# A change to a kernel

A Trainium2 kernel in raw Bass for eight cores. Each change is traced through the code before it is run; then its result is given, and at the end why.

## The inputs

From the reference program:

~~~python
kernel_name = 'mk_recurrent_d1_jaxref_1024_a8fac0'
~~~

The reference program's inputs, by name, type and shape, before any split over the cores:

~~~text
L0_attn_hidden_states: float32 [16, 2048, 1024]
L0_attn_x0_mu: float32 [1024]
L0_attn_x0_w: float32 [160, 1024]
L0_attn_x2_w: float32 [1024, 160]
L0_attn_x_bias: float32 [5, 1024]
L0_attn_r_w: float32 [512, 1024]
L0_attn_w_w1: float32 [64, 1024]
L0_attn_w_w2: float32 [512, 64]
L0_attn_w_b2: float32 [512]
L0_attn_k_w: float32 [512, 1024]
L0_attn_v_w: float32 [1024, 1024]
L0_attn_g_w: float32 [1024, 1024]
L0_attn_bonus: float32 [4, 128]
L0_attn_gn_w: float32 [1024]
L0_attn_gn_b: float32 [1024]
L0_attn_o_w: float32 [1024, 1024]
L0_ffn_w_gate: int32 [3072, 1024]
L0_ffn_w_up: int32 [3072, 1024]
L0_ffn_w_down: int32 [1024, 3072]
~~~

## The kernel

This version passes the check below. Parts that the changes do not touch are left out, as marked.

~~~python
import numpy as np
import concourse.bass as bass
import concourse.mybir as mybir
from concourse.bass_utils import run_bass_kernel_spmd
F32 = mybir.dt.float32
BF16 = mybir.dt.bfloat16
I32 = mybir.dt.int32
U8 = mybir.dt.uint8
AF = mybir.ActivationFunctionType
ALU = mybir.AluOpType
AX = mybir.AxisListType
B, L, D = 16, 2048, 1024
NCORES = 8
SPC = B // NCORES
T = 512
NMT = L // T
NST = T // 128
TH = T // 2
NC = D // 128
KD, VD, NH, DK, DV, CH = 512, 1024, 4, 128, 256, 32
GLR, LR, HHID = 64, 32, 3072
NHC = HHID // 128
EPS = 1e-5
INV127 = 1.0 / 127.0
NCH = T // CH
W33 = NCH * 33
def host_consts():
    t = np.arange(128)
    sel = np.tile((t[:, None] < t[None, :]).astype(np.uint8), (1, NH))
    ident = np.zeros((128, 64), np.int32)
    ident[t, t // 2] = np.where(t % 2, 0x3F800000, 0x3F80)
    return {"c_ident": ident, "c_sel": sel}
IR, IW, IK, IV, IG = 0, 1, 2, 3, 4
X0_ORDER = [IR, IK, IV, IG, IW]
def host_weights(inp):
    d = {}
    def lhsT_tiles(w):
        o, i = w.shape
        return np.ascontiguousarray(w.T.reshape(i // 128, 128, o).transpose(1, 0, 2))
    def halves(w):
        return np.stack([lhsT_tiles(w[0:512]), lhsT_tiles(w[512:1024])])
# ... lines 42 to 67 left out
    wd = np.asarray(inp["L0_ffn_w_down"])
    gu = np.stack([wg.reshape(NHC, 128, NC, 128).transpose(0, 3, 2, 1),
                   wu.reshape(NHC, 128, NC, 128).transpose(0, 3, 2, 1)], axis=2)
    d["w_gu"] = np.ascontiguousarray(gu)
    d["w_fd"] = np.ascontiguousarray(
        wd.T.reshape(NHC, 128, 2, 512).transpose(2, 1, 0, 3))
    return d
WSHAPES = {
# ... lines 76 to 82 left out
    "w_x0mu": ([128, NC], F32),
    "w_gu": ([NHC, 128, 2, NC, 128], I32), "w_fd": ([2, 128, NHC, 512], I32),
    "c_ident": ([128, 64], I32), "c_sel": ([128, NH * 128], U8),
}
N_MT = SPC * NMT
LAST = N_MT - 1
NGU = 6
RING = ["r", "k", "v0", "v1", "g0", "g1", "o0", "o1"]
LAST_CAST_GU = [3 if h < 4 else 2 + (h + h // 4) % 4 for h in range(NHC)]
LAST_CAST_RING = [3, 3, 3, 3, 4, 4, 1, 1]
LAST_CAST_WD = [[0, 0, 0, 0], [0, 0, 0, 0]]
LAST_CAST = 5
MIX_POS = {IW: 0, IR: 1, IK: 2, IV: 3, IG: 4}
XIN_SLOT = {IW: 0, IR: 1, IK: 0, IV: 1, IG: 0}
def tally(uses):
    casts = plain = kept = 0
    for i, last in uses:
        if i <= last:
            casts += 1
            kept += i == last
        else:
            plain += 1
    return casts, plain, kept
def gu_counts(it, hc):
    return tally([(i, LAST_CAST_GU[h]) for i in range(it + 1)
                  for h in range(hc % NGU, NHC, NGU) if (i, h) <= (it, hc)])
def ring_counts(it, j):
    return tally([(i, LAST_CAST_RING[h]) for i in range(it + 1)
                  for h in range(j % 4, 8, 4) if (i, h) <= (it, j)])
def wd_counts(it, half, g):
    return tally([(i, LAST_CAST_WD[h][g]) for i in range(it + 1)
                  for h in range(2) if (i, h) <= (it, half)])
def build_program():
    nc = bass.Bass("TRN2", target_bir_lowering=False,
                   dynamic_dma_scratch_size=8192)
    x_d = nc.dram_tensor("x", [SPC, L, D], F32, kind="ExternalInput").ap()
    out_d = nc.dram_tensor("out", [SPC, L, D], F32, kind="ExternalOutput").ap()
    wdr = {n: nc.dram_tensor(n, shp, dt, kind="ExternalInput").ap()
           for n, (shp, dt) in WSHAPES.items()}
    kept_gu = nc.dram_tensor("kept_gu", [NHC, 128, 2, NC, 128], BF16).ap()
    kept_ring = nc.dram_tensor("kept_ring", [8, 128, NC, 512], BF16).ap()
    kept_wd = nc.dram_tensor("kept_wd", [2, 4, 128, 6, 512], BF16).ap()
    ring_src = [wdr["w_r"], wdr["w_k"], wdr["w_v"][0], wdr["w_v"][1],
                wdr["w_g"][0], wdr["w_g"][1], wdr["w_o"][0], wdr["w_o"][1]]
    A = nc.alloc_sbuf_tensor
# ... lines 128 to 140 left out
    sb_smask = A("sb_smask", [128, W33], BF16)
    sb_wd = A("sb_wd", [128, NHC, 512], BF16)
    sb_gu = A("sb_gu", [128, NGU, 2, NC, 128], BF16)
    sb_hall = A("sb_hall", [128, NHC, T], BF16)
    sb_xnT = A("sb_xnT", [128, NC, T], BF16)
    sb_dT = A("sb_dT", [128, NC, T], BF16)
    sb_xin = A("sb_xin", [128, 2, NC, T], BF16)
    sb_v = A("sb_v", [128, NST, VD], BF16)
    sb_gate = A("sb_gate", [128, NST, VD], BF16)
    sb_q = A("sb_q", [128, NH, T], BF16)
# ... lines 151 to 161 left out
    sb_ogT = A("sb_ogT", [128, NC, 128], BF16)
# ... lines 163 to 181 left out
    xnt = [dT_f[:, 3072:4096], sb_x5[:].rearrange("p s t -> p (s t)")]
# ... lines 183 to 205 left out
    PB = [nc.alloc_psum_tensor("PB%d" % i, [128, 512], F32) for i in range(8)]
    GB = [PB[0], PB[2]]
    UB = [PB[1], PB[3]]
    PM = PB[4:8]
# ... lines 210 to 216 left out
    def S(name):
        if name not in sems:
            sems[name] = nc.alloc_semaphore(name)
        return sems[name]
# ... lines 221 to 234 left out
    (a_stat, a_x5, a_silu, a_h1, a_q, a_k, a_we, a_exE, a_exI, a_exS, a_dd,
     a_v, a_g, a_D, a_ksT, a_ogT) = (S("a_" + n) for n in (
         "stat", "x5", "silu", "h1", "q", "k", "we", "exE", "exI", "exS", "dd",
         "v", "g", "D", "ksT", "ogT"))
    (v_init, v_xnt, v_xnT, v_xin0, v_mx, v_xin, v_h, v_qk, v_dg, v_scan, v_suf,
     v_fac, v_S, v_o, v_sel, v_bn, v_og, v_sg, v_out) = (
         S("v_" + n) for n in (
             "init", "xnt", "xnT", "xin0", "mx", "xin", "h", "qk", "dg", "scan",
             "suf", "fac", "S", "o", "sel", "bn", "og", "sg", "out"))
    (t_xn, t_gu, t_x0, t_mx, t_w1, t_r, t_k, t_w2, t_dg, t_v, t_g, t_mt, t_ks,
     t_o, t_ow, t_wd, t_D, t_og, t_O) = (S("t_" + n) for n in (
         "xn", "gu", "x0", "mx", "w1", "r", "k", "w2", "dg", "v", "g", "mt",
         "ks", "o", "ow", "wd", "D", "og", "O"))
    p_ln, p_gn, p_mean, p_msq, p_var, p_ve = (
        S("p_" + n) for n in ("ln", "gn", "mean", "msq", "var", "ve"))
    d_rep = {n: S("d_rep%d" % n) for n in (IR, IK, IV, IG)}
    d_xp = [S("d_xp0"), S("d_xp1")]
    p_init, v_lbn = S("p_init"), S("v_lbn")
    d_sel, v_ones, t_gnb, a_gnb, a_wx = (S("d_sel"), S("v_ones"), S("t_gnb"), S("a_gnb"), S("a_wx"))
    with nc.Block() as pre:
        first_x = d_x + d_xp
        all_sems = [s_ for s_ in sems.values() if s_ not in first_x + [d_id]]
        n_sp = len(all_sems) // 10
        @pre.sync
        def _(e):
            for j in range(NST):
                e.sem_clear(first_x[j])
                e.dma_start(x_first[j], x_d[0, j * 128:(j + 1) * 128, :]
                            ).then_inc(first_x[j], 16)
            for s_ in all_sems[:n_sp]:
                e.sem_clear(s_)
        @pre.gpsimd
        def _(e):
            for s_ in all_sems[n_sp::4]:
                e.sem_clear(s_)
        @pre.scalar
        def _(e):
            e.sem_clear(d_id)
            e.dma_start(sb_id[:].bitcast(I32), wdr["c_ident"]).then_inc(d_id, 16)
            for s_ in all_sems[n_sp + 1::4]:
                e.sem_clear(s_)
        @pre.vector
        def _(e):
            for s_ in all_sems[n_sp + 2::4]:
                e.sem_clear(s_)
        @pre.tensor
        def _(e):
            for s_ in all_sems[n_sp + 3::4]:
                e.sem_clear(s_)
    def tok(it, t):
        s, m = divmod(it, NMT)
        return s, slice(m * T + t * 128, m * T + (t + 1) * 128)
    def out_banks(it, t):
        return PB[2:4] if it == LAST and t == 2 else P_o
    def d_unit(u):
        return (u % 4, u // 4)
    def sync_program(e):
        def load_x(it, j):
            n = 4 * it + j
            s, ts = tok(it, j)
            if j < 2:
                e.wait_ge(t_v, 8 * it)
            else:
                e.wait_ge(v_xnt, n - 1)
            e.dma_start(x_ln[j % 2], x_d[s, ts, :]).then_inc(d_x[j % 2], 16)
        def load_res(it, t):
            s, ts = tok(it, t)
            if t < 2:
                e.wait_ge(t_g, 8 * (it + 1))
            else:
                e.wait_ge(t_D, 8 * it + 5)
            e.dma_start(res[t], x_d[s, ts, :]).then_inc(d_res[t], 16)
        def store_out(it, t):
            s, ts = tok(it, t)
            e.wait_ge(v_out, 4 * it + t + 1)
            if it == LAST and t == 3:
                e.dma_start(out_d[s, ts, 0:512], res[t][:, 0:512]
                            ).then_inc(d_out[t], 16)
                e.wait_ge(v_out, 4 * it + t + 2)
                e.dma_start(out_d[s, ts, 512:1024], res[t][:, 512:1024]
                            ).then_inc(d_out[t], 16)
                return
            e.dma_start(out_d[s, ts, :], res[t]).then_inc(d_out[t], 16)
        def replicate_x5(it, n):
            if n == IG:
                e.wait_ge(t_mx, 10 * it + 2 * MIX_POS[IR] + 2)
            else:
                e.wait_ge(a_x5, it + 1)
            for j in range(4):
                e.dma_start(x5_rep[n][32 * j:32 * j + 32, :], x5_src[n]
                            ).then_inc(d_rep[n], 16)
        def keep_gu(it, hc):
            if it != LAST_CAST_GU[hc]:
                return
            e.wait_ge(d_gu[hc % NGU], 16 * gu_counts(it, hc)[0])
            e.dma_start(kept_gu[hc], sb_gu[:, hc % NGU]
                        ).then_inc(k_gu[hc % NGU], 16)
        def keep_ring(it, j):
            if it != LAST_CAST_RING[j]:
                return
            e.wait_ge(d_ring[j % 4], 32 * ring_counts(it, j)[0])
            e.dma_start(kept_ring[j], sb_ring[:, j % 4]
                        ).then_inc(k_ring[j % 4], 16)
        def keep_wd(it, half, g):
            if it != LAST_CAST_WD[half][g]:
                return
            e.wait_ge(d_wd[g], 32 * wd_counts(it, half, g)[0])
            e.dma_start(kept_wd[half, g], sb_wd[:, 6 * g:6 * g + 6, :]
                        ).then_inc(k_wd[g], 16)
        e.dma_start(sb_sel[:], wdr["c_sel"]).then_inc(d_sel, 16)
        for it in range(N_MT):
            nxt = it + 1 < N_MT
            keep_gu(it, 4)
            keep_gu(it, 5)
            replicate_x5(it, IR)
            replicate_x5(it, IK)
            replicate_x5(it, IV)
            for hc in range(6, 9):
                keep_gu(it, hc)
            replicate_x5(it, IG)
            keep_gu(it, 9)
            keep_ring(it, 2)
            for hc in range(10, 13):
                keep_gu(it, hc)
            keep_ring(it, 3)
            for hc in range(13, 17):
                keep_gu(it, hc)
            keep_ring(it, 4)
            for hc in range(17, 22):
                keep_gu(it, hc)
            if nxt:
                load_x(it + 1, 0)
                load_x(it + 1, 1)
            keep_ring(it, 5)
            keep_gu(it, 22)
            keep_gu(it, 23)
            load_res(it, 0)
            load_res(it, 1)
            if nxt:
                load_x(it + 1, 2)
            for g in range(4):
                keep_wd(it, 0, g)
            if nxt:
                load_x(it + 1, 3)
            keep_ring(it, 6)
            keep_ring(it, 7)
            if nxt:
                for hc in range(4):
                    keep_gu(it + 1, hc)
            load_res(it, 2)
            load_res(it, 3)
            store_out(it, 0)
            for g in range(4):
                keep_wd(it, 1, g)
            store_out(it, 1)
            if nxt:
                keep_ring(it + 1, 0)
                keep_ring(it + 1, 1)
            store_out(it, 2)
            store_out(it, 3)
        for t in range(NST):
            e.wait_ge(d_out[t], 16 * (N_MT + t // 3))
    def pool_program(e):
        def cast_gu(it, hc):
            if it > LAST_CAST_GU[hc]:
                return
            n = it * NHC + hc
            sl = hc % NGU
            if n >= NGU:
                e.wait_ge(t_gu, n - NGU + 1)
                kept = gu_counts(*divmod(n - NGU, NHC))[2]
                if kept:
                    e.wait_ge(k_gu[sl], 16 * kept)
            e.dma_start(sb_gu[:, sl], wdr["w_gu"][hc],
                        max_dma_last_dim=8192).then_inc(d_gu[sl], 16)
        def cast_ring(it, j, p):
# ... lines 411 to 419 left out
            elif j < 4 and it:
                e.wait_ge(t_O, 4 * it)
            elif j == 4:
                e.wait_ge(t_r, it + 1)
# ... lines 424 to 453 left out
        def ln_rstd(it, j):
# ... lines 455 to 466 left out
            e.wait_ge(a_stat, stats)
            e.wait_ge(v_xnt, n - 3)
            e.tensor_scalar(out=lr[:, 0:1], in0=st[:, 0:1], scalar1=1.0 / D,
                            scalar2=None, op0=ALU.mult)
# ... lines 471 to 482 left out
        def gn_rstd(it, t):
            n = 4 * it + t
            e.wait_ge(v_bn, n + 1)
            if n:
                e.wait_ge(v_og, n)
            e.tensor_scalar(out=sb_ve[:], in0=sb_mv[:, :, 1], scalar1=EPS,
                            scalar2=None, op0=ALU.add).then_inc(p_ve, 1)
            e.wait_ge(p_ve, n + 1)
            e.tensor_tensor(out=sb_rs[:], in0=sb_ve[:], in1=sb_mh[:],
                            op=ALU.pow).then_inc(p_gn, 1)
# ... lines 493 to 544 left out
        for it in range(N_MT):
# ... lines 546 to 582 left out
    def scalar_program(e):
        def load_gu(it, hc):
            if it >= N_MT or it <= LAST_CAST_GU[hc]:
                return
            sl = hc % NGU
            kept = gu_counts(it, hc)[2]
            if it <= LAST_CAST + 1:
                e.wait_ge(k_gu[sl], 16 * kept)
            e.dma_start(sb_gu[:, sl], kept_gu[hc]).then_inc(l_gu[sl], 16)
        def load_ring(it, j):
            if it >= N_MT or it <= LAST_CAST_RING[j]:
                return
            sl = j % 4
            kept = ring_counts(it, j)[2]
            if it <= LAST_CAST + 1:
                e.wait_ge(k_ring[sl], 16 * kept)
            e.dma_start(sb_ring[:, sl], kept_ring[j]).then_inc(l_ring[sl], 16)
        def load_wd(it, half, g):
            if it >= N_MT or it <= LAST_CAST_WD[half][g]:
                return
            k = 2 * it + half
            if g < 3:
                e.wait_ge(t_wd, 3 * (k - 1) + g + 1)
            if it <= LAST_CAST + 1:
                e.wait_ge(k_wd[g], 16 * wd_counts(it, half, g)[2])
            e.dma_start(sb_wd[:, 6 * g:6 * g + 6, :], kept_wd[half, g]
                        ).then_inc(l_wd[g], 16)
        def ln_stat(it, j):
            n = 4 * it + j
            src = x_ln[j % 2]
            e.wait_ge(d_x[j % 2], 16 * (n // 2))
            e.wait_ge(p_ln, n - 3)
            e.wait_ge(v_h, NHC * it)
            e.drain()
            e.activation(out=junk, in_=src, func=AF.Copy,
                         bias=0.0, scale=1.0, accum_out=sb_ls[:, j, 0:1])
            e.drain()
            e.activation(out=junk, in_=src, func=AF.Square,
                         accum_out=sb_ls[:, j, 1:2]).then_inc(a_stat, 1)
        def silu_gu(it, hc):
            p = hc % 2
            n = it * NHC + hc
            e.wait_ge(t_gu, n + 1)
            if n >= 2:
                e.wait_ge(v_h, n - 1)
            e.activation(out=sb_scr[:, p, :], in_=GB[p][:], func=AF.Silu,
                         bias=0.0, scale=INV127).then_inc(a_silu, 1)
            load_gu(*divmod(n + NGU, NHC))
        def silu_down(it, u):
            t, half = d_unit(u)
            e.wait_ge(t_D, 8 * it + u + 1)
            if u == 0 and it:
                e.wait_ge(v_sg, 4 * it)
            e.activation(out=gff[:, t * D + half * 512:t * D + half * 512 + 512],
                         in_=PB[u % 2][:], func=AF.Silu, bias=0.0, scale=INV127
                         ).then_inc(a_D, 1)
        def copy_ksT(it, t):
            e.wait_ge(t_ks, 4 * it + t + 1)
            e.activation(out=sb_ksT[:].rearrange("p h t -> p (h t)"),
                         in_=P_tr[:, 0:512], func=AF.Copy, bias=0.0, scale=1.0
                         ).then_inc(a_ksT, 1)
        def copy_ogT(it, t):
            n = 4 * it + t
            e.wait_ge(t_og, n + 1)
            if n:
                e.wait_ge(t_O, n)
            e.activation(out=sb_ogT[:].rearrange("p c t -> p (c t)"), in_=P_og,
                         func=AF.Copy, bias=0.0, scale=1.0).then_inc(a_ogT, 1)
        def decay_exps(it):
            for h in range(NH):
                e.wait_ge(t_w2, 4 * it + h + 1)
                if h == 0:
                    e.wait_ge(v_init, 1)
                    if it:
                        e.wait_ge(v_sg, 4 * it)
                e.activation(out=sb_wc[:, h, :, 1:33],
# ... lines 659 to 684 left out
        for j in range(NST):
            e.wait_ge(t_xn, j + 1)
            e.activation(out=sb_xnT[:, :, j * 128:(j + 1) * 128],
                         in_=P_first[j % 2].rearrange("p (c t) -> p c t", c=NC),
                         func=AF.Copy, bias=0.0, scale=1.0).then_inc(v_xnT, 1)
        def copy_gn(k):
            dst = (sb_gnw, sb_gnb)[k // 2][:]
            e.wait_ge(t_gnb, k + 1)
            e.activation(out=dst[:, 512 * (k % 2):512 * (k % 2) + 512],
                         in_=PM[k % 2][:], func=AF.Copy, bias=0.0, scale=1.0
                         ).then_inc(a_gnb, 1)
# ... lines 696 to 706 left out
        for it in range(N_MT):
# ... lines 708 to 777 left out
            for t in range(NST):
# ... lines 779 to 786 left out
                if t == 1:
# ... lines 788 to 790 left out
                    load_wd(it, 1, 2)
                elif t == 2:
                    copy_ogT(it, 1)
                silu_down(it, 2 * t + 1)
                if t == 1:
                    load_wd(it, 1, 3)
            if nxt:
                copy_ogT(it, 2)
                silu_gu(it + 1, 0)
                copy_ogT(it, 3)
                silu_gu(it + 1, 1)
    def vector_program(e):
        def make_h(it, hc):
            p = hc % 2
            n = it * NHC + hc
            e.wait_ge(a_silu, n + 1)
            if hc == 0 and it:
                e.wait_ge(t_D, 8 * it)
            e.scalar_tensor_tensor(out=sb_hall[:, hc, :], in0=UB[p][:],
                                   scalar=INV127, in1=sb_scr[:, p, :],
                                   op0=ALU.mult, op1=ALU.mult).then_inc(v_h, 1)
        def ln_xnt(it, j):
            n = 4 * it + j
            e.wait_ge(p_ln, n + 1)
            if n >= 2:
                e.wait_ge(t_xn, n - 1)
            e.tensor_scalar(out=xnt[j % 2],
                            in0=x_ln[j % 2] if it else x_first[j],
                            scalar1=sb_lr[:, j, 0:1], op0=ALU.subtract,
                            scalar2=sb_lr[:, j, 4:5], op1=ALU.mult
                            ).then_inc(v_xnt, 1)
        def copy_xnT(it, j):
            n = 4 * it + j
            e.wait_ge(t_xn, n + 1)
            if j == 0 and it:
                e.wait_ge(t_gu, NHC * it)
            e.tensor_copy(out=sb_xnT[:, :, j * 128:(j + 1) * 128],
                          in_=P_tr.rearrange("p (c t) -> p c t", c=NC)
                          ).then_inc(v_xnT, 1)
        def shift_and_xin0(it):
            if it and it % NMT == 0:
                e.wait_ge(t_ow, 4 * it)
                e.memset(sb_stash[:], 0.0)
                e.memset(sb_S[:].rearrange("p h v -> p (h v)"), 0.0)
                e.memset(sb_Sb[:].rearrange("p h v -> p (h v)"), 0.0)
            if it == 0:
                e.wait_ge(d_cst, 32)
                e.wait_ge(v_xnT, 4)
            e.drain()
            e.tensor_tensor(out=sb_dT[:, :, 0:1], in0=sb_stash[:],
                            in1=sb_xnT[:, :, 0:1], op=ALU.subtract)
            e.tensor_tensor(out=sb_dT[:, :, 1:T], in0=sb_xnT[:, :, 0:T - 1],
                            in1=sb_xnT[:, :, 1:T], op=ALU.subtract)
            e.drain()
            e.tensor_copy(out=sb_stash[:], in_=sb_xnT[:, :, T - 1:T])
            for c in range(NC):
                e.tensor_scalar(out=sb_xin[:, 1, c, :], in0=sb_dT[:, c, :],
                                scalar1=sb_x0mu[:, c:c + 1], scalar2=None,
                                op0=ALU.mult)
            e.drain()
            e.tensor_tensor(out=sb_xin[:, 1], in0=sb_xin[:, 1], in1=sb_xnT[:],
                            op=ALU.add).then_inc(v_xin0, 1)
        def mix_half(it, n, half):
# ... lines 854 to 856 left out
            if half == 0:
                if n == IW:
                    if it:
                        e.wait_ge(t_g, 8 * it)
                        e.wait_ge(d_out[0], 16 * it)
                        e.wait_ge(d_out[1], 16 * it)
                elif n == IR:
                    e.wait_ge(t_x0, it + 1)
                elif n == IK:
                    e.wait_ge(t_w1, it + 1)
                elif n == IV:
                    e.wait_ge(t_r, it + 1)
                else:
                    e.wait_ge(t_k, it + 1)
            for j in range(4):
# ... lines 872 to 876 left out
        def mix_sum(it, n):
            p = XIN_SLOT[n]
            e.drain()
            e.tensor_tensor(out=sb_xin[:, p], in0=sb_xin[:, p], in1=sb_xnT[:],
                            op=ALU.add).then_inc(v_xin, 1)
        def bcast(g):
            return g.unsqueeze(2).broadcast_to([128, NH * NCH, CH])
        def chunks(x):
            return x[:].rearrange("p h (c j) -> p (h c) j", j=CH)
        def flat(x):
            return x[:].rearrange("p h t -> p (h t)")
        def qk_product(it):
            e.wait_ge(a_q, 4 * it + 4)
            e.wait_ge(a_k, 4 * it + 4)
            if it:
                e.wait_ge(t_mt, 4 * it)
            e.tensor_tensor(out=flat(sb_x64), in0=flat(sb_q), in1=flat(sb_k),
                            op=ALU.mult).then_inc(v_qk, 1)
        def clear_pads(it):
            e.memset(sb_wc[:, :, :, 0:1], 0.0)
        def copy_diag(it):
            e.wait_ge(t_dg, it + 1)
            e.tensor_copy(out=sb_diag[:], in_=PM[3][:, 0:16]).then_inc(v_dg, 1)
        def factors(it):
            for h in range(NH):
                e.wait_ge(a_we, 4 * it + h + 1)
                w1d = sb_wc[:, h].rearrange("p c j -> p (c j)")
                e.tensor_tensor_scan(out=w1d, data0=sb_smask[:], data1=w1d,
                                     initial=0.0, op0=ALU.mult, op1=ALU.add
                                     ).then_inc(v_scan, 1)
            e.drain()
            if it:
                e.wait_ge(t_og, 4 * it)
            for h in range(NH):
                e.tensor_tensor(out=suf[:, h], in0=sb_wc[:, h, :, 1:33],
                                in1=sb_wc[:, h, :, 32:33].broadcast_to(
                                    [128, NCH, 32]),
                                op=ALU.subtract).then_inc(v_suf, 1)
            e.wait_ge(a_exE, 4 * it + 4)
            e.tensor_tensor(out=flat(sb_q), in0=flat(sb_q), in1=flat(sb_qt),
                            op=ALU.mult)
            e.wait_ge(a_exI, 4 * it + 4)
            e.tensor_tensor(out=flat(sb_ke), in0=flat(sb_ke), in1=flat(sb_k),
                            op=ALU.mult)
            e.wait_ge(a_dd, it + 1)
# ... lines 922 to 943 left out
            def half_blocks(x, half):
                return x[:].rearrange("p h (b f j) -> p (h b) f j", f=2, j=64
                                      )[:, :, half, :].rearrange(
                                          "p b (c j) -> p b c j", j=CH)
# ... lines 948 to 960 left out
        def select_scores(it, t):
            e.wait_ge(t_mt, 4 * it + t + 1)
            if it == 0 and t == 0:
                e.wait_ge(d_sel, 16)
            e.copy_predicated(out=sb_mt[:].rearrange("p h t -> p (h t)"),
                              mask=sb_sel[:], data=P_mt[:]).then_inc(v_sel, 1)
        def update_state(it, t):
            e.wait_ge(t_ow, 4 * it + t + 1)
            for h in range(NH):
                e.scalar_tensor_tensor(
                    out=sb_S[:, h, :], in0=sb_S[:, h, :],
                    scalar=sb_GS[:, 4 * h + t:4 * h + t + 1],
                    in1=P_w[h // 2][:, 256 * (h % 2):256 * (h % 2) + 256],
                    op0=ALU.mult, op1=ALU.add)
            e.drain()
            e.tensor_copy(out=sb_Sb[:].rearrange("p h v -> p (h v)"),
                          in_=sb_S[:].rearrange("p h v -> p (h v)")
                          ).then_inc(v_S, 1)
        def evac_o(it, t):
            for h in range(NH):
                if h % 2 == 0:
                    e.wait_ge(t_o, 8 * it + 2 * t + h // 2 + 1)
                i = e.scalar_tensor_tensor(
                    out=o_sb[:, 256 * h:256 * h + 256],
                    in0=sb_v[:, t, 256 * h:256 * h + 256],
                    scalar=sb_diag[:, 4 * t + h:4 * t + h + 1],
                    in1=P_o[h // 2][:, 256 * (h % 2):256 * (h % 2) + 256],
                    op0=ALU.mult, op1=ALU.add)
                if h % 2:
                    i.then_inc(v_o, 1)
        def group_stats(it, t):
            e.drain()
            for h in range(NH):
                e.bn_stats(out=sb_bs[:, h, :], in_=o_sb[:, 256 * h:256 * h + 256])
            e.drain()
            for h in range(NH):
                i = e.bn_aggr(out=sb_mv[:, h, :], in_=sb_bs[:, h, :])
            i.then_inc(v_bn, 1)
        def group_norm(it, t):
# ... lines 1000 to 1014 left out
            e.tensor_tensor(out=sb_gate[:, t, :], in0=z_sb, in1=sb_gate[:, t, :],
                            op=ALU.mult).then_inc(v_og, 1)
        def output(it, t):
            if t >= 2:
                e.drain()
            po = out_banks(it, t)
            if it == LAST and t == 3:
                e.wait_ge(a_D, 8 * it + 8)
                e.wait_ge(d_res[t], 16 * (it + 1))
                for half in range(2):
                    hs = slice(512 * half, 512 * half + 512)
                    e.wait_ge(t_O, 4 * it + t + 1 + half)
                    e.tensor_tensor(
                        out=sg_sb[:, hs], in0=po[half][:],
# ... lines 1029 to 1034 left out
                return
            e.wait_ge(t_O, 4 * it + t + 1)
            e.wait_ge(a_D, 8 * it + 5 + t)
            for half in range(2):
# ... lines 1039 to 1050 left out
        def first_stat(j):
            e.wait_ge(d_x[j] if j < 2 else d_xp[j - 2], 16)
            e.bn_stats(out=sb_bs[:, 2 * (j % 2), :], in_=x_first[j][:, 0:512])
            e.bn_stats(out=sb_bs[:, 2 * (j % 2) + 1, :],
                       in_=x_first[j][:, 512:1024])
            e.drain()
            e.bn_aggr(out=sb_lr[:, j, 0:2],
                      in_=sb_bs[:, 2 * (j % 2):2 * (j % 2) + 2, :].rearrange(
                          "p a b -> p (a b)")).then_inc(v_lbn, 1)
# ... lines 1060 to 1081 left out
        for it in range(N_MT):
# ... lines 1083 to 1117 left out
            make_h(it, 20)
            mix_half(it, IG, 1)
            mix_sum(it, IG)
            make_h(it, 21)
            make_h(it, 22)
            make_h(it, 23)
            if nxt:
                ln_xnt(it + 1, 0)
            select_scores(it, 0)
            for t in range(NST):
                evac_o(it, t)
                update_state(it, t)
                if nxt:
                    copy_xnT(it + 1, t)
                group_stats(it, t)
                if t < 3:
                    select_scores(it, t + 1)
                if nxt and t < 3:
                    ln_xnt(it + 1, t + 1)
                group_norm(it, t)
                if t >= 2:
                    output(it, t - 2)
            if nxt:
                shift_and_xin0(it + 1)
                make_h(it + 1, 0)
            output(it, 2)
            if nxt:
                make_h(it + 1, 1)
            output(it, 3)
    def tensor_program(e):
        def warm(k):
            for _ in range(k):
                e.matmul(PM[0][:, 0:128], sb_id[:], sb_id[:], start=True,
                         stop=True)
        def xn_transpose(it, j):
            n = 4 * it + j
            e.wait_ge(v_xnt, n + 1)
            if it:
                e.wait_ge(a_ksT, 4 * (it - 1) + j + 1)
            elif j >= 2:
                e.wait_ge(v_xnT, n - 1)
            dst = P_tr if it else P_first[j % 2]
            for c in range(NC):
                i = e.transpose(dst[:, c * 128:(c + 1) * 128],
                                xnt[j % 2][:, c * 128:(c + 1) * 128], sb_id[:])
            i.then_inc(t_xn, 1)
        def gate_up(it, hc):
            p = hc % 2
            n = it * NHC + hc
            sl = n % NGU
            casts, plain, _ = gu_counts(it, hc)
            if it <= LAST_CAST_GU[hc]:
                e.wait_ge(d_gu[sl], 16 * casts)
            else:
                e.wait_ge(l_gu[sl], 16 * plain)
            if hc < 2:
                e.wait_ge(v_xnT, 4 * (it + 1))
                if it:
                    e.wait_ge(a_D, 8 * it - 1)
                    e.wait_ge(v_sel, 4 * it)
            else:
                e.wait_ge(v_h, n - 1)
            for c in range(NC):
                e.matmul(GB[p][:], sb_gu[:, sl, 0, c, :], sb_xnT[:, c, :],
                         start=(c == 0), stop=(c == NC - 1))
            if hc == 0 and it:
                e.wait_ge(a_D, 8 * it)
            for c in range(NC):
                i = e.matmul(UB[p][:], sb_gu[:, sl, 1, c, :], sb_xnT[:, c, :],
                             start=(c == 0), stop=(c == NC - 1))
            i.then_inc(t_gu, 1)
        def wait_ring(it, j):
            casts, plain, _ = ring_counts(it, j)
            if it <= LAST_CAST_RING[j]:
                e.wait_ge(d_ring[j % 4], 32 * casts)
            else:
                e.wait_ge(l_ring[j % 4], 16 * plain)
        def wait_wd(it, half, g):
            casts, plain, _ = wd_counts(it, half, g)
            if it <= LAST_CAST_WD[half][g]:
                e.wait_ge(d_wd[g], 32 * casts)
            else:
                e.wait_ge(l_wd[g], 16 * plain)
        def mix_round(it, n, half):
            if half:
                e.wait_ge(v_mx, 40 * it + 8 * MIX_POS[n] + 4)
            elif n != IW:
                e.wait_ge(d_rep[n], 64 * (it + 1))
            for j in range(4):
# ... lines 1207 to 1214 left out
        def wait_xin(it, n):
            e.wait_ge(v_xin, 5 * it + MIX_POS[n] + 1)
        def scores(it, t):
            if t == 0:
                e.wait_ge(v_fac, it + 1)
                e.wait_ge(v_h, NHC * (it + 1))
            else:
                e.wait_ge(v_sel, 4 * it + t)
            b = 128 * t
            for h in range(NH):
                o0 = 128 * h
                for c in range(4):
                    q0 = b + 32 * c
                    e.matmul(P_mt[32 * c:32 * c + 32, o0 + 32 * c:o0 + 32 * c + 32],
                             sb_ke[:, h, q0:q0 + 32], sb_q[:, h, q0:q0 + 32],
                             start=True, stop=True, tile_position=(0, 32 * c),
                             skip_group_check=True)
                for c in range(2):
                    q0 = b + 32 * c
                    e.matmul(P_mt[32 * c:32 * c + 32, o0 + 64:o0 + 128],
                             sb_x64[:, h, q0:q0 + 32],
                             sb_x64[:, h, b + 64:b + 128],
                             start=True, stop=True, tile_position=(0, 32 * c),
                             skip_group_check=True)
                for c in (2, 0):
                    q0 = b + 32 * c
                    i = e.matmul(P_mt[32 * c:32 * c + 32,
                                      o0 + 32 * c + 32:o0 + 32 * c + 64],
                                 sb_k[:, h, q0:q0 + 32],
                                 sb_q[:, h, q0 + 32:q0 + 64],
                                 start=True, stop=True, tile_position=(0, 32 * c),
                                 skip_group_check=True)
            i.then_inc(t_mt, 1)
        def ks_transpose(it, t):
            if t == 0:
                e.wait_ge(v_h, NHC * (it + 1))
            elif it + 1 < N_MT:
                e.wait_ge(v_xnT, 4 * (it + 1) + t)
            else:
                e.wait_ge(a_ksT, 4 * it + t)
            for h in range(NH):
                i = e.transpose(P_tr[:, h * 128:(h + 1) * 128],
                                sb_ks[:, h, 128 * t:128 * t + 128], sb_id[:])
            i.then_inc(t_ks, 1)
        def out_and_kv(it, t):
            e.wait_ge(v_sel, 4 * it + t + 1)
            e.wait_ge(a_ksT, 4 * it + t + 1)
            if t:
                e.wait_ge(v_S, 4 * it + t)
                e.wait_ge(v_o, 8 * it + 2 * t)
                if t == 3:
                    e.wait_ge(v_sg, 4 * it + 1)
            for h in range(NH):
                po = P_o[h // 2][:, 256 * (h % 2):256 * (h % 2) + 256]
                vv = sb_v[:, t, h * 256:(h + 1) * 256]
                if t == 0:
                    e.wait_ge(a_g, 8 * it + 5 + h // 2)
                e.matmul(po, sb_mt[:, h, :], vv, start=True, stop=False,
                         skip_group_check=True)
                i = e.matmul(po, sb_qt[:, h, 128 * t:128 * t + 128],
                             sb_Sb[:, h, :], start=False, stop=True,
                             skip_group_check=True)
                if h % 2:
                    i.then_inc(t_o, 1)
            if t >= 2:
                e.wait_ge(a_ogT, 4 * it + t - 1)
            for h in range(NH):
                pw = P_w[h // 2][:, 256 * (h % 2):256 * (h % 2) + 256]
                if t == 0:
                    e.wait_ge(a_g, 8 * it + 7 + h // 2)
                i = e.matmul(pw, sb_ksT[:, h, :],
                             sb_v[:, t, h * 256:(h + 1) * 256],
                             start=True, stop=True, skip_group_check=True)
            i.then_inc(t_ow, 1)
        def down_first(it, u):
            t, half = d_unit(u)
            if u >= 2:
                e.wait_ge(a_D, 8 * it + u - 1)
            for hc in range(12):
                if hc % 6 == 0 and t == 0:
                    wait_wd(it, half, hc // 6)
                i = e.matmul(PB[u % 2][:], sb_hall[:, hc, 128 * t:128 * t + 128],
                             sb_wd[:, hc, :], start=(hc == 0), stop=False,
                             skip_group_check=True)
                if t == 3 and hc % 6 == 5:
                    i.then_inc(t_wd, 1)
        def down_second(it, u):
            t, half = d_unit(u)
            for hc in range(12, NHC):
                if hc % 6 == 0 and t == 0:
                    wait_wd(it, half, hc // 6)
                i = e.matmul(PB[u % 2][:], sb_hall[:, hc, 128 * t:128 * t + 128],
                             sb_wd[:, hc, :], start=False, stop=(hc == NHC - 1),
                             skip_group_check=True)
                if t == 3 and hc == 17:
                    i.then_inc(t_wd, 1)
            i.then_inc(t_D, 1)
        def og_transpose(it, t):
            s = min(t + 1, 3)
            e.wait_ge(v_og, 4 * it + t + 1)
            e.wait_ge(v_S, 4 * it + s + 1)
            if t == 3 or (it == LAST and t == 2):
                e.wait_ge(a_ogT, 4 * it + t)
            for c in range(NC):
                i = e.transpose(P_og[:, c * 128:(c + 1) * 128],
                                sb_gate[:, t, c * 128:(c + 1) * 128], sb_id[:])
            i.then_inc(t_og, 1)
        def out_proj(it, t):
            po = out_banks(it, t)
            e.wait_ge(a_ogT, 4 * it + t + 1)
            if it == LAST and t == 2:
                e.wait_ge(a_ksT, 4 * it + 4)
                e.wait_ge(v_sel, 4 * it + 4)
            elif it == LAST and t == 3:
                e.wait_ge(v_sg, 4 * it + 2)
            elif t >= 2:
                e.wait_ge(v_sg, 4 * it + t)
            for half in range(2):
                wait_ring(it, 6 + half)
                e.wait_ge(v_o, 8 * it + 2 * min(t + 2, 3) + half + 1)
                for c in range(NC):
                    i = e.matmul(po[half][:], sb_ogT[:, c, :],
                                 sb_ring[:, 2 + half, c, :], start=(c == 0),
                                 stop=(c == NC - 1), skip_group_check=True)
                if it == LAST and t == 3 and half == 0:
                    i.then_inc(t_O, 1)
            i.then_inc(t_O, 1)
        e.wait_ge(d_id, 16)
        for j in range(NST):
            warm((36, 10, 6, 6)[j])
            xn_transpose(0, j)
        warm(8)
        def spread_gn(k):
            if k:
                e.wait_ge(a_gnb, k)
            for j in range(2):
                e.matmul(PM[j][:], gn_ones, gn_rows[:, k + j, :], start=True,
                         stop=True).then_inc(t_gnb, 1)
        gate_up(0, 0)
        e.wait_ge(v_ones, 1)
        e.wait_ge(d_gn, 16)
        spread_gn(0)
        gate_up(0, 1)
        spread_gn(2)
        for it in range(N_MT):
            nxt = it + 1 < N_MT
            e.wait_ge(v_xin0, it + 1)
            if it == 0:
                e.wait_ge(d_x0w, 16)
                e.wait_ge(a_wx, 1)
            else:
                e.wait_ge(a_ogT, 4 * it)
            for c in range(NC):
                e.matmul(PM[2][:], sb_wx0[:, c, 0:128], sb_xin[:, 1, c, :],
                         start=(c == 0), stop=(c == NC - 1))
            for c in range(NC):
                for s in range(2):
                    i = e.matmul(PM[3][64 * s:64 * s + 64, 0:TH],
                                 sb_wxw[:, c, :, :].rearrange("p a r -> p (a r)"),
                                 sb_xin[:, 1, c, TH * s:TH * s + TH],
                                 start=(c == 0), stop=(c == NC - 1),
                                 tile_position=(0, 64 * s),
                                 skip_group_check=True)
            i.then_inc(t_x0, 1)
            gate_up(it, 2)
            e.wait_ge(a_x5, it + 1)
            if it == 0:
                e.wait_ge(d_x2w, 32)
            else:
                e.wait_ge(v_sg, 4 * it)
            mix_round(it, IW, 0)
# ... lines 1386 to 1482 left out
                    ks_transpose(it, 0)
                for t in range(NST):
                    if half == 1:
                        e.wait_ge(a_g, 8 * it + t + 1)
                    for c in range(NC):
                        i = e.matmul(PM[t][:],
                                     sb_xin[:, 0, c, 128 * t:128 * t + 128],
                                     sb_ring[:, half, c, :], start=(c == 0),
                                     stop=(c == NC - 1))
                    i.then_inc(t_g, 1)
            for t in range(NST):
                out_and_kv(it, t)
                if nxt:
                    xn_transpose(it + 1, t)
                if t < 3:
                    scores(it, t + 1)
                if t >= 2:
                    out_proj(it, t - 2)
                down_first(it, 2 * t)
                down_second(it, 2 * t)
                if t < 3:
                    ks_transpose(it, t + 1)
                if t == 3 and not nxt:
                    og_transpose(it, 2)
                down_first(it, 2 * t + 1)
                if t in (1, 2):
                    og_transpose(it, t - 1)
                if t == 3 and not nxt:
                    out_proj(it, 2)
                    og_transpose(it, 3)
                down_second(it, 2 * t + 1)
            if nxt:
                og_transpose(it, 2)
                gate_up(it + 1, 0)
# ... lines 1517 to 1545 left out
~~~

## The check

Each version is built for the chip and then run in the instruction-level simulator with its race detector on. The run must end, and the outputs must be finite and agree with the reference within bounds. A version can fail by a data race, a semaphore race, a deadlock, NaN or inf, wrong values, a read of memory that it has not written, or a refusal by the build. The simulator fills memory that was never written with NaN and refuses most reads of bytes that still belong to an earlier tile.

## Change 1, to the kernel above

~~~diff
--- before.py
+++ after.py
@@ -92,6 +92,7 @@
 LAST_CAST_RING = [3, 3, 3, 3, 4, 4, 1, 1]
 LAST_CAST_WD = [[0, 0, 0, 0], [0, 0, 0, 0]]
 LAST_CAST = 5
+XB0 = 4
 MIX_POS = {IW: 0, IR: 1, IK: 2, IV: 3, IG: 4}
 XIN_SLOT = {IW: 0, IR: 1, IK: 0, IV: 1, IG: 0}
 def tally(uses):
@@ -112,6 +113,16 @@
 def wd_counts(it, half, g):
     return tally([(i, LAST_CAST_WD[h][g]) for i in range(it + 1)
                   for h in range(2) if (i, h) <= (it, half)])
+def by_dma(it):
+    return it >= XB0
+def xn_pe(n):
+    return min(n, 4 * (XB0 + 1))
+def xn_dma(n):
+    return n - xn_pe(n)
+def og_pe(n):
+    return min(n, 4 * XB0) + max(0, n - (4 * LAST + 2))
+def og_dma(n):
+    return n - og_pe(n)
 def build_program():
     nc = bass.Bass("TRN2", target_bir_lowering=False,
                    dynamic_dma_scratch_size=8192)
@@ -249,6 +260,7 @@
         S("p_" + n) for n in ("ln", "gn", "mean", "msq", "var", "ve"))
     d_rep = {n: S("d_rep%d" % n) for n in (IR, IK, IV, IG)}
     d_xp = [S("d_xp0"), S("d_xp1")]
+    d_xt, d_og = [S("d_xt0"), S("d_xt1")], [S("d_og0"), S("d_og1")]
     p_init, v_lbn = S("p_init"), S("v_lbn")
     d_sel, v_ones, t_gnb, a_gnb, a_wx = (S("d_sel"), S("v_ones"), S("t_gnb"), S("a_gnb"), S("a_wx"))
     with nc.Block() as pre:
@@ -284,6 +296,24 @@
     def tok(it, t):
         s, m = divmod(it, NMT)
         return s, slice(m * T + t * 128, m * T + (t + 1) * 128)
+    def og_by_dma(it, t):
+        return by_dma(it) and not (it == LAST and t >= 2)
+    def ogT(it, t):
+        if og_by_dma(it, t) and t % 2:
+            return sb_q[:].rearrange("p h t -> p (h t)")[:, 0:1024].rearrange(
+                "p (c t) -> p c t", c=NC)
+        return sb_ogT[:]
+    def wait_dma_pairs(e, pair, count):
+        for p in range(2):
+            if (count + 1 - p) // 2:
+                e.wait_ge(pair[p], 16 * ((count + 1 - p) // 2))
+    def wait_xn_blocks(e, n):
+        wait_dma_pairs(e, d_xt, xn_dma(n))
+        if not xn_dma(n):
+            e.wait_ge(v_xnT, n)
+    def wait_og_blocks(e, n):
+        wait_dma_pairs(e, d_og, og_dma(n))
+        e.wait_ge(a_ogT, og_pe(n))
     def out_banks(it, t):
         return PB[2:4] if it == LAST and t == 2 else P_o
     def d_unit(u):
@@ -341,6 +371,54 @@
             e.wait_ge(d_wd[g], 32 * wd_counts(it, half, g)[0])
             e.dma_start(kept_wd[half, g], sb_wd[:, 6 * g:6 * g + 6, :]
                         ).then_inc(k_wd[g], 16)
+        def transpose_xn(it, j):
+            n = 4 * it + j
+            e.wait_ge(v_xnt, n + 1)
+            if j == 0:
+                e.wait_ge(t_gu, NHC * it)
+                e.wait_ge(v_xin, 5 * it)
+            e.dma_start_transpose(sb_xnT[:, :, 128 * j:128 * j + 128],
+                                  xnt[j % 2]).then_inc(d_xt[j % 2], 16)
+        def transpose_og(it, t):
+            if not og_by_dma(it, t):
+                return
+            e.wait_ge(v_og, 4 * it + t + 1)
+            if t % 2:
+                e.wait_ge(t_mt, 4 * it + 4)
+                e.wait_ge(t_O, 4 * it + t - 1)
+            else:
+                e.wait_ge(t_O, 4 * it + max(t - 1, 0))
+            e.dma_start_transpose(ogT(it, t), sb_gate[:, t, :]
+                                  ).then_inc(d_og[t % 2], 16)
+        def late_loop(it):
+            nxt = it + 1 < N_MT
+            if nxt:
+                load_x(it + 1, 2)
+                transpose_xn(it + 1, 0)
+            load_res(it, 0)
+            load_res(it, 1)
+            if nxt:
+                load_x(it + 1, 3)
+                transpose_xn(it + 1, 1)
+            transpose_og(it, 0)
+            if nxt:
+                transpose_xn(it + 1, 2)
+            transpose_og(it, 1)
+            if nxt:
+                transpose_xn(it + 1, 3)
+            load_res(it, 2)
+            load_res(it, 3)
+            store_out(it, 0)
+            transpose_og(it, 2)
+            store_out(it, 1)
+            transpose_og(it, 3)
+            if nxt:
+                for hc in range(4):
+                    keep_gu(it + 1, hc)
+                keep_ring(it + 1, 0)
+                keep_ring(it + 1, 1)
+            store_out(it, 2)
+            store_out(it, 3)
         e.dma_start(sb_sel[:], wdr["c_sel"]).then_inc(d_sel, 16)
         for it in range(N_MT):
             nxt = it + 1 < N_MT
@@ -368,6 +446,9 @@
             keep_ring(it, 5)
             keep_gu(it, 22)
             keep_gu(it, 23)
+            if by_dma(it):
+                late_loop(it)
+                continue
             load_res(it, 0)
             load_res(it, 1)
             if nxt:
@@ -643,7 +724,9 @@
                          ).then_inc(a_ksT, 1)
         def copy_ogT(it, t):
             n = 4 * it + t
-            e.wait_ge(t_og, n + 1)
+            if og_by_dma(it, t):
+                return
+            e.wait_ge(t_og, og_pe(n + 1))
             if n:
                 e.wait_ge(t_O, n)
             e.activation(out=sb_ogT[:].rearrange("p c t -> p (c t)"), in_=P_og,
@@ -813,7 +896,9 @@
             n = 4 * it + j
             e.wait_ge(p_ln, n + 1)
             if n >= 2:
-                e.wait_ge(t_xn, n - 1)
+                wait_dma_pairs(e, d_xt, xn_dma(n - 1))
+                if not xn_dma(n - 1):
+                    e.wait_ge(t_xn, n - 1)
             e.tensor_scalar(out=xnt[j % 2],
                             in0=x_ln[j % 2] if it else x_first[j],
                             scalar1=sb_lr[:, j, 0:1], op0=ALU.subtract,
@@ -836,6 +921,8 @@
             if it == 0:
                 e.wait_ge(d_cst, 32)
                 e.wait_ge(v_xnT, 4)
+            elif by_dma(it - 1):
+                wait_xn_blocks(e, 4 * (it + 1))
             e.drain()
             e.tensor_tensor(out=sb_dT[:, :, 0:1], in0=sb_stash[:],
                             in1=sb_xnT[:, :, 0:1], op=ALU.subtract)
@@ -906,7 +993,8 @@
                                      ).then_inc(v_scan, 1)
             e.drain()
             if it:
-                e.wait_ge(t_og, 4 * it)
+                e.wait_ge(t_og, og_pe(4 * it))
+                wait_dma_pairs(e, d_og, og_dma(4 * it))
             for h in range(NH):
                 e.tensor_tensor(out=suf[:, h], in0=sb_wc[:, h, :, 1:33],
                                 in1=sb_wc[:, h, :, 32:33].broadcast_to(
@@ -1127,7 +1215,7 @@
             for t in range(NST):
                 evac_o(it, t)
                 update_state(it, t)
-                if nxt:
+                if nxt and not by_dma(it):
                     copy_xnT(it + 1, t)
                 group_stats(it, t)
                 if t < 3:
@@ -1171,7 +1259,7 @@
             else:
                 e.wait_ge(l_gu[sl], 16 * plain)
             if hc < 2:
-                e.wait_ge(v_xnT, 4 * (it + 1))
+                wait_xn_blocks(e, 4 * (it + 1))
                 if it:
                     e.wait_ge(a_D, 8 * it - 1)
                     e.wait_ge(v_sel, 4 * it)
@@ -1248,7 +1336,7 @@
         def ks_transpose(it, t):
             if t == 0:
                 e.wait_ge(v_h, NHC * (it + 1))
-            elif it + 1 < N_MT:
+            elif it + 1 < N_MT and not by_dma(it):
                 e.wait_ge(v_xnT, 4 * (it + 1) + t)
             else:
                 e.wait_ge(a_ksT, 4 * it + t)
@@ -1277,7 +1365,7 @@
                 if h % 2:
                     i.then_inc(t_o, 1)
             if t >= 2:
-                e.wait_ge(a_ogT, 4 * it + t - 1)
+                wait_og_blocks(e, 4 * it + t - 1)
             for h in range(NH):
                 pw = P_w[h // 2][:, 256 * (h % 2):256 * (h % 2) + 256]
                 if t == 0:
@@ -1310,18 +1398,20 @@
                     i.then_inc(t_wd, 1)
             i.then_inc(t_D, 1)
         def og_transpose(it, t):
+            if og_by_dma(it, t):
+                return
             s = min(t + 1, 3)
             e.wait_ge(v_og, 4 * it + t + 1)
             e.wait_ge(v_S, 4 * it + s + 1)
             if t == 3 or (it == LAST and t == 2):
-                e.wait_ge(a_ogT, 4 * it + t)
+                e.wait_ge(a_ogT, og_pe(4 * it + t))
             for c in range(NC):
                 i = e.transpose(P_og[:, c * 128:(c + 1) * 128],
                                 sb_gate[:, t, c * 128:(c + 1) * 128], sb_id[:])
             i.then_inc(t_og, 1)
         def out_proj(it, t):
             po = out_banks(it, t)
-            e.wait_ge(a_ogT, 4 * it + t + 1)
+            wait_og_blocks(e, 4 * it + t + 1)
             if it == LAST and t == 2:
                 e.wait_ge(a_ksT, 4 * it + 4)
                 e.wait_ge(v_sel, 4 * it + 4)
@@ -1333,7 +1423,7 @@
                 wait_ring(it, 6 + half)
                 e.wait_ge(v_o, 8 * it + 2 * min(t + 2, 3) + half + 1)
                 for c in range(NC):
-                    i = e.matmul(po[half][:], sb_ogT[:, c, :],
+                    i = e.matmul(po[half][:], ogT(it, t)[:, c, :],
                                  sb_ring[:, 2 + half, c, :], start=(c == 0),
                                  stop=(c == NC - 1), skip_group_check=True)
                 if it == LAST and t == 3 and half == 0:
@@ -1363,7 +1453,8 @@
                 e.wait_ge(d_x0w, 16)
                 e.wait_ge(a_wx, 1)
             else:
-                e.wait_ge(a_ogT, 4 * it)
+                e.wait_ge(a_ogT, og_pe(4 * it))
+                e.wait_ge(v_S, 4 * it)
             for c in range(NC):
                 e.matmul(PM[2][:], sb_wx0[:, c, 0:128], sb_xin[:, 1, c, :],
                          start=(c == 0), stop=(c == NC - 1))
@@ -1492,7 +1583,7 @@
                     i.then_inc(t_g, 1)
             for t in range(NST):
                 out_and_kv(it, t)
-                if nxt:
+                if nxt and not by_dma(it):
                     xn_transpose(it + 1, t)
                 if t < 3:
                     scores(it, t + 1)
~~~

### Trace

1. The hunks in order.
- `XB0 = 4`; with N_MT = 8 and LAST = 7, DMA mode covers `it` 4..7.
- Helpers `by_dma`, `xn_pe/xn_dma`, `og_pe/og_dma`: counts only.
- Four semaphores `d_xt0/1`, `d_og0/1`.
- `og_by_dma`, `ogT` (odd t goes to the first 1024 elements of `sb_q`), and wait helpers.
- Sync: `transpose_xn`, `transpose_og`, `late_loop`, and a branch with `continue`.
- Scalar: `copy_ogT` skips DMA blocks.
- Vector: waits in `ln_xnt`, `shift_and_xin0`, `factors`; `copy_xnT` skipped.
- Tensor: waits in `gate_up`, `ks_transpose`, `out_and_kv`, `og_transpose`, `out_proj`, x0; `xn_transpose` skipped; `out_proj` reads `ogT`.

2. Counts. `xn_pe(n)=min(n,20)`: iterations 0..4 get xn from the tensor engine, since the skip tests `by_dma(it)` for blocks of `it+1`. So n = 20..31 are DMA blocks, 12 in all. `og_pe(n)=min(n,16)+max(0,n-30)`: blocks 16..29 are DMA, and 30 and 31 use the tensor engine, which matches `og_by_dma`. Both DMA ranges start at an even n, so parity p receives (count+1-p)//2 increments. Example: block (6,1) needs count 27-1 = 26, `og_dma` = 10, so `d_og1` >= 80. Increments: two in it 4, two in it 5, one in it 6, which is 5 x 16 = 80. The sums agree.

3. Are the new semaphores cleared? `S("d_xt0")` and its siblings run before `all_sems` is formed, so the pre block clears them.

4. Can two DMAs in flight fill one count? The Trainium skill, on DMA, warns that two transfers sharing a semaphore can meet a wait early. `d_xt0` at n=20 and 22: the second needs `v_xnt` 23, and `ln_xnt` for n=22 waits `xn_dma(21)=1`, so `d_xt0>=16`. At n=24 it waits `xn_dma(23)=3`, so `d_xt0>=32`. The odd parity behaves alike. For `d_og0`, t=2 waits `t_O` 4it+1, and out_proj(it,0) had waited on block t=0. For `d_og1`, t=3 waits `t_O` 4it+2, and t=1 of the next iteration waits `t_O` 4(it+1). At most one is in flight per semaphore.

5. Writes to `sb_xnT`. `transpose_xn(it+1,0)` waits `t_gu` 24(it+1) and `v_xin` 5(it+1): every gate_up and mix_sum read of iteration `it` is over, and the stash copy precedes them on the vector queue. Blocks j=1..3 are issued later on the same sync queue, so those waits cover them. Readers: `gate_up` hc<2 waits `d_xt` both at 32 for it=5. `shift_and_xin0(5)` waits the same before reading and before rewriting `sb_dT`, which holds xnt[0]. xnt[1] is `sb_x5`; its next scalar write follows the x0 matmuls, which wait `v_xin0`. At it=4, `by_dma(3)` is false and `v_xnT` 20 is waited. Ordered.

6. Writes to `ogT`. Even t: among the `out_proj` calls, `sb_ogT` was last read by out_proj(it-1,2) for t=0 (`t_O` 4it), and by out_proj(it,0) for t=2 (`t_O` 4it+1). Odd t: `sb_q` is read by every `scores`; `t_mt` 4it+4 covers scores(it,3), and the vector reads precede `v_fac`. t=3 adds `t_O` 4it+2, after out_proj(it,1). The next q write comes from a projection issued on the tensor queue; the printed part of the loop puts `out_proj` ahead of it only up to the cut at 1517, and matmuls finish in program order by the Trainium skill on TensorE. The scalar lines that write `sb_q` are left out.

7. Could `res[2]` or `res[3]`, loaded after `t_D` 8it+5, share bytes with `sb_q`? Their definitions stand in the left-out lines 163 to 205. The printed lines do not settle it, and no fault is charged to it. This is the weakest spot.

8. Source WAR. `transpose_og` reads `sb_gate[:, t]`. `factors` now waits `t_og` 16 plus `d_og` for `og_dma(20)=4`, both at 32, before `suf` in it=5. The gate projection of it+1 follows out_proj(it,3) if the tail holds it, which waited on all `d_og`. Closed.

9. Deadlock walk at it=4. Sync: load_x(5,2) needs `v_xnt` 21; transpose_xn(5,0) the same; load_res 0 and 1 need `t_g` 40; load_x(5,3) and transpose_xn(5,1) need `v_xnt` 22, which the vector engine gives at t=0 before group_norm(4,0); transpose_og(4,0) needs `v_og` 17 and `t_O` 16.
Tensor at t=2: out_and_kv waits count 17, so `d_og0` 16, already obtainable. Then scores(4,3) and out_proj(4,0).
Sync: transpose_xn(5,2) needs `v_xnt` 23, given at vector t=1; transpose_og(4,1) needs `t_mt` 20, from scores(4,3) just issued.
Tensor at t=3: out_and_kv waits `d_og1` 16, now available.
Vector at t=2: ln_xnt(5,3) waits both `d_xt` at 16, from the transposes already issued. transpose_xn(5,3) then runs, load_res 2 and 3 need `t_D` 37, store_out(4,0) needs output(4,0), transpose_og(4,2) needs `v_og` 19, store_out(4,1) needs output(4,1) after out_proj(4,1), and transpose_og(4,3) needs `t_O` 18. out_proj(4,2) and (4,3) wait on nothing behind these. No cycle.

10. Last trip, it=7. `late_loop(7)` skips xn. og_transpose(7,2) waits `a_ogT` 16 and copy_ogT waits `t_og` og_pe(31)=17; (7,3) uses 17 and 18. out_proj(7,2) waits `og_dma(31)=14`, seven per parity, 112 each; the fourteen DMAs supply exactly that. copy_ogT(7,2) waits `t_O` 30, after out_proj(7,0) read `sb_ogT`.

11. PSUM waits that disappear. P_tr: `ks_transpose` t>=1 now waits `a_ksT`. Before gate_up(5,1) writes a bank that may be P_tr, out_and_kv(4,3) has waited `a_ksT` 20 on the same tensor queue. P_w: the old og_transpose carried `v_S` 4it+4; the x0 block now has `v_S` 4it before PM[2] and PM[3]. Within an iteration, out_and_kv waits `v_S` itself. P_o still waits `v_sg`.

12. Dropped keeps. `late_loop` lacks keep_wd and keep_ring 6/7: their last casts are iterations 0 and 1, so no trip at it>=4 needs them. keep_gu(it+1, 0..3) has last cast 3 and does nothing there. keep_gu for iterations 4 and 5 with hc>=4 stays ahead of the branch.

13. Legality. The transposes run only on sync, so there is one descriptor stream, and by the Trainium skill on DMA the crossbar corruption needs two. The operands are 2-byte, 128 partitions, with SBUF destinations and blocks of 256 bytes. The block layout out[p,c,t] from in[t,128c+p] is what the matmuls expect; the Trainium skill does not say how this builder call orders it.

14. Weighing. The scalar queue loses its `copy_ogT` waits, and `load_ring` carries no reuse wait of its own; its call sites are left out, yet `silu_gu` and `silu_down` still tie that queue to the tensor engine. No printed line shows an unordered access, a wrong count or a cycle. The riskiest new access is the odd og block into `sb_q`, closed by `e.wait_ge(t_mt, 4 * it + 4)` and the `t_O` wait. The forecast is a pass; if it fails, a data race on an unseen alias is likeliest.

Verdict before the run: it passes the check (chance of passing: 70 in 100).

### Result

The version passed the check. It also gave the right result on a Trainium2 chip.

## Why change 1 passed

A near version failed with a semaphore race:

~~~text
SemaphoreRace: DVE (I-5474) waits for semaphore $224 d_xt >= 16, which can be met by SP (I-487) (incremented it to 16) and also by SP (I-495) (incremented it to 32): on hardware the wait may pass after either.
~~~

From that version to this one:

~~~diff
--- before.py
+++ after.py
@@ -119,9 +119,9 @@
     return min(n, 4 * (XB0 + 1))
 def xn_dma(n):
-    return 16 * (n - xn_pe(n))
+    return n - xn_pe(n)
 def og_pe(n):
     return min(n, 4 * XB0) + max(0, n - (4 * LAST + 2))
 def og_dma(n):
-    return 16 * (n - og_pe(n))
+    return n - og_pe(n)
 def build_program():
     nc = bass.Bass("TRN2", target_bir_lowering=False,
@@ -261,5 +261,5 @@
     d_rep = {n: S("d_rep%d" % n) for n in (IR, IK, IV, IG)}
     d_xp = [S("d_xp0"), S("d_xp1")]
-    d_xt, d_og = S("d_xt"), S("d_og")
+    d_xt, d_og = [S("d_xt0"), S("d_xt1")], [S("d_og0"), S("d_og1")]
     p_init, v_lbn = S("p_init"), S("v_lbn")
     d_sel, v_ones, t_gnb, a_gnb, a_wx = (S("d_sel"), S("v_ones"), S("t_gnb"), S("a_gnb"), S("a_wx"))
@@ -304,12 +304,14 @@
                 "p (c t) -> p c t", c=NC)
         return sb_ogT[:]
+    def wait_dma_pairs(e, pair, count):
+        for p in range(2):
+            if (count + 1 - p) // 2:
+                e.wait_ge(pair[p], 16 * ((count + 1 - p) // 2))
     def wait_xn_blocks(e, n):
-        if xn_dma(n):
-            e.wait_ge(d_xt, xn_dma(n))
-        else:
+        wait_dma_pairs(e, d_xt, xn_dma(n))
+        if not xn_dma(n):
             e.wait_ge(v_xnT, n)
     def wait_og_blocks(e, n):
-        if og_dma(n):
-            e.wait_ge(d_og, og_dma(n))
+        wait_dma_pairs(e, d_og, og_dma(n))
         e.wait_ge(a_ogT, og_pe(n))
     def out_banks(it, t):
@@ -377,5 +379,5 @@
                 e.wait_ge(v_xin, 5 * it)
             e.dma_start_transpose(sb_xnT[:, :, 128 * j:128 * j + 128],
-                                  xnt[j % 2]).then_inc(d_xt, 16)
+                                  xnt[j % 2]).then_inc(d_xt[j % 2], 16)
         def transpose_og(it, t):
             if not og_by_dma(it, t):
@@ -388,5 +390,5 @@
                 e.wait_ge(t_O, 4 * it + max(t - 1, 0))
             e.dma_start_transpose(ogT(it, t), sb_gate[:, t, :]
-                                  ).then_inc(d_og, 16)
+                                  ).then_inc(d_og[t % 2], 16)
         def late_loop(it):
             nxt = it + 1 < N_MT
@@ -895,7 +897,6 @@
             e.wait_ge(p_ln, n + 1)
             if n >= 2:
-                if xn_dma(n - 1):
-                    e.wait_ge(d_xt, xn_dma(n - 1))
-                else:
+                wait_dma_pairs(e, d_xt, xn_dma(n - 1))
+                if not xn_dma(n - 1):
                     e.wait_ge(t_xn, n - 1)
             e.tensor_scalar(out=xnt[j % 2],
@@ -994,6 +995,5 @@
             if it:
                 e.wait_ge(t_og, og_pe(4 * it))
-                if og_dma(4 * it):
-                    e.wait_ge(d_og, og_dma(4 * it))
+                wait_dma_pairs(e, d_og, og_dma(4 * it))
             for h in range(NH):
                 e.tensor_tensor(out=suf[:, h], in0=sb_wc[:, h, :, 1:33],
~~~

The change could most easily have broken where two transposes are in flight together. On SP, `transpose_xn(it + 1, 1)` waits for `v_xnt` (22 when `it` is 4) but never for the landing of block 0, so both may be outstanding when `ln_xnt(5, 2)` needs block 0 alone: `xn_dma(21)` is 1.

The near version counted both on one `d_xt`, and DVE waited for 16. Its message says this wait can be met by I-487 (to 16) and also by I-495 (to 32). These are the transposes of blocks 20 and 21, the first two increments of `d_xt` on SP, and the wait is that of `ln_xnt(5, 2)`, the only vector wait on `d_xt` for 16. The DMA skill page gives the rule: each engine of a DMA adds its own increments, so a later DMA can fill an earlier one's count. Where a wait counts only the first of two DMAs in flight, each slot needs its own semaphore.

Here `.then_inc(d_xt[j % 2], 16)` gives each `xnt` slot its own semaphore. Block 22 cannot be issued on `d_xt0` until `v_xnt` reaches 23, which comes after the vector wait for `d_xt0 >= 16`. `d_og` is split the same way: `t = 2` waits for `t_O` at `4 * it + 1`, after `out_proj(it, 0)` has consumed block 0. The single `d_og` is not named in the message.

The trace in hindsight. Step 4 decided it: at most one transpose in flight per semaphore, with the right counts (`xn_dma(21)` 1, `xn_dma(23)` 3).
Step 6 is false for `it` 4: `sb_ogT` "was last read by out_proj(it-1,2)"; iteration 3 is not in DMA mode, so the last `out_proj` that reads it is `out_proj(3, 3)`. The `t_O` wait of 16 covers it.
Step 5's "v_xnT 20 is waited" holds for `gate_up(4, 0)`, not for `shift_and_xin0(4)`, where neither branch runs.
Steps 6, 7, 8, 11 and 14 leaned on left-out lines (`sb_q` writers, the loop tail, `res`, `P_tr`, `load_ring` calls). The simulator pass leaves no reported fault there, nor in the transpose layout of step 13; the chip run gave right values.

To carry over. When a change hands tensor-engine copies to DMA, check for each completion semaphore that the next DMA on it cannot be issued until the previous one has landed or each wait that counts the previous one but not the next has passed; two slots in flight together need two semaphores when a wait counts only one of them.
